# A change to a kernel

A Trainium2 kernel in raw Bass for eight cores. Each change is traced through the code before it is run; then its result is given, and at the end why.

## The inputs

From the reference program:

~~~python
kernel_name = 'mk_macaron_d1_jaxref_2048_02b817'
def setup_inputs(seed: int = 0):
    np.random.seed(seed)
    _w = jnp.asarray
    def _L0_attn_setup():
        import jax, jax.numpy as jnp
        import numpy as np
        HIDDEN = 2048
        NUM_HEADS = 16
        HEAD_DIM = 128
        WINDOW = 1024
        ROPE_THETA = 10000.0
        B, L = (1, 4096)
        def _apply_rotary(x, cos, sin):
            d2 = x.shape[-1] // 2
            x1, x2 = (x[..., :d2], x[..., d2:])
            return jnp.concatenate([x1 * cos - x2 * sin, x2 * cos + x1 * sin], axis=-1)
        key = jax.random.key(seed)
        k0, k1, k2, k3, k4 = jax.random.split(key, 5)
        s = 1.0 / np.sqrt(HIDDEN)
        return {'hidden_states': jax.random.normal(k0, (B, L, HIDDEN), dtype=jnp.float32), 'wq': jax.random.normal(k1, (HIDDEN, NUM_HEADS * HEAD_DIM), dtype=jnp.float32) * s, 'wk': jax.random.normal(k2, (HIDDEN, NUM_HEADS * HEAD_DIM), dtype=jnp.float32) * s, 'wv': jax.random.normal(k3, (HIDDEN, NUM_HEADS * HEAD_DIM), dtype=jnp.float32) * s, 'wo': jax.random.normal(k4, (NUM_HEADS * HEAD_DIM, HIDDEN), dtype=jnp.float32) * s}
    _L0_attn_in = _L0_attn_setup()
    def _L0_ffn_setup():
        import jax, jax.numpy as jnp
        import numpy as np
        TOP_K = 2
        SCALING = 32.0 / 16.0
        key = jax.random.key(seed)
        k1, k2, k3, k4 = jax.random.split(key, 4)
        B, S, D = (4, 2048, 2048)
        E, R = (8, 16)
        x = jax.random.normal(k1, (B, S, D), dtype=jnp.float32)
        gate_w = jax.random.normal(k2, (E, D), dtype=jnp.float32) * 0.02
        lora_A = jax.random.normal(k3, (E, R, D), dtype=jnp.float32) * 0.02
        lora_B = jax.random.normal(k4, (E, D, R), dtype=jnp.float32) * 0.02
        return {'x': x, 'gate_w': gate_w, 'lora_A': lora_A, 'lora_B': lora_B}
    _L0_ffn_in = _L0_ffn_setup()
    _d = {
        "L0_attn_hidden_states": _L0_attn_in["hidden_states"],
        "L0_attn_wq": _L0_attn_in["wq"],
        "L0_attn_wk": _L0_attn_in["wk"],
        "L0_attn_wv": _L0_attn_in["wv"],
        "L0_attn_wo": _L0_attn_in["wo"],
        "L0_ffn_gate_w": _L0_ffn_in["gate_w"],
        "L0_ffn_lora_A": _L0_ffn_in["lora_A"],
        "L0_ffn_lora_B": _L0_ffn_in["lora_B"],
    }
    _x0 = _d["L0_attn_hidden_states"]
    _d["L0_attn_hidden_states"] = jax.random.normal(jax.random.fold_in(jax.random.key(seed), 1), (4, 4096, 2048), dtype=_x0.dtype)
    del _x0
    return _d
~~~

## The kernel

This version passes the check below. Parts that the changes do not touch are left out, as marked.

~~~python
import numpy as np
import ml_dtypes
import concourse.bass as bass
import concourse.mybir as mybir
from concourse.bass_utils import run_bass_kernel_spmd
from concourse.bass import AP
from collections import namedtuple
from contextlib import ExitStack
F32 = mybir.dt.float32
BF16 = mybir.dt.bfloat16
U8 = mybir.dt.uint8
U32 = mybir.dt.uint32
AX = mybir.AxisListType.X
ALU = mybir.AluOpType
AF = mybir.ActivationFunctionType
BSZ, SEQ, D = 4, 4096, 2048
NH, HD, WIN = 16, 128, 1024
NCH = 16
SCALE_Q = float(128.0 ** -0.5)
NEG = -1.0e30
ER = 128
GAW = 8 + ER
G = 5
RING = 16
PTB = 6
PTW = 1152
KTB = 11
MAXT, MAXQ = 22, 18
Role = namedtuple("Role", "NT OFF NQ")
ROLES = (Role(18, 0, 18), Role(22, 8, 14))
FIRST = (0, 18)
def own_rows(core):
    r = core % 2
    return core // 2, FIRST[r] * 128, ROLES[r].NQ * 128
def bf(x):
    return np.asarray(x, dtype=ml_dtypes.bfloat16)
def _rope_columns(positions, ntiles):
    inv = 1.0 / (10000.0 ** (np.arange(0, HD, 2, dtype=np.float64) / HD))
    fr = inv[:, None] * np.asarray(positions, np.float64)[None, :]
    c, s = np.cos(fr), np.sin(fr)
    t = lambda v: v.reshape(128, ntiles, 128).transpose(1, 0, 2)
    return np.concatenate([t(np.concatenate([c, c])), t(np.concatenate([s, -s]))], axis=2)
def _host_prepare(x, wq, wk, wv, wo, gate_w, lora_A, lora_B):
# ... lines 44 to 58 left out
    for b in range(BSZ):
        for r in range(2):
            R = ROLES[r]
# ... lines 62 to 68 left out
SEMS = (
# ... lines 70 to 88 left out
class Kern:
    def __init__(self, nc, ctx):
        self.nc = nc
        dt = lambda n, s, d, k: nc.dram_tensor(n, s, d, kind=k).ap()
# ... lines 93 to 114 left out
        sb = lambda n, s, d: ctx.enter_context(nc.sbuf_tensor(n, s, d))
# ... lines 116 to 140 left out
        self.xw = [self.w1[:, 20480 + 4096 * j:24576 + 4096 * j].bitcast(F32) for j in range(3)]
        self.pT = [v(PTW * j, PTW) for j in range(PTB)]
        self.p = [v(20480, 1024), v(21504, 1024), v(6912, 1024)]
        self.xk = [self.xu[0][:, 512 * j:512 * j + 512].bitcast(BF16) for j in range(2)]
        self.xv = [self.xu[0][:, 1024 + 512 * j:1536 + 512 * j].bitcast(BF16) for j in range(2)]
        self.wqs = [self.xu[0][:], self.xu[1][:], v(12288, 4096).bitcast(F32)]
        self.q2T = [v(7936 + 512 * j, 512) for j in range(2)]
        self.o1T = [v(8960 + 512 * j, 512) for j in range(2)]
        self.ys = [v(7936 + 1024 * j, 1024).bitcast(F32) for j in range(2)]
        self.yl = self.ys + [v(20480 + 1024 * j, 1024).bitcast(F32) for j in range(2)]
        self.yl += [v(1024 * j, 1024).bitcast(F32) for j in range(4)]
        self.unTB = [v(10240, 2048), v(12288, 2048), self.xu[1][:, 1024:2048].bitcast(BF16)]
        self.oT = self.unTB[0:2]
        self.qT = [v(14336 + 1024 * j, 1024) for j in range(2)]
        self.q_sb = [v(16384 + 512 * j, 512) for j in range(2)]
        self.qt = [v(9984, 256), v(17408, 256), v(17664, 256)]
        self.x3 = v(16384, 2048)
        self.x3T = v(18432, 2048)
        self.o_sb = [v(22528 + 512 * j, 512) for j in range(3)]
        self.eps = sb("eps_sb", [128, 1], F32)
        self.stat = two("stat", [128, 24], F32)
        self.mv = two("mv", [128, 2], F32)
        self.lnv = two("lnv", [128, 1], F32)
        self.warm = sb("warm", [128, 1], F32)
        self.rstd = two("rstd", [128, 1], F32)
        self.nmr = sb("nmr", [128, 1], F32)
        self.top = sb("top", [128, 8], F32)
        self.nt0 = sb("nt0", [128, 1], F32)
        self.gden = sb("gden", [128, 1], F32)
        self.grd = sb("grd", [128, 1], F32)
        self.p8 = sb("p8", [128, 8], F32)
        self.pm8 = sb("pm8", [128, 8], F32)
        self.g_sb = sb("g_sb", [128, GAW], F32)
        self.ch = sb("ch", [128, ER], BF16)
        self.chT = sb("chT", [128, 128], BF16)
        self.nm = sb("nm", [128, 4], F32)
        self.sums = sb("sums", [128, 16], F32)
        self.rcp = sb("rcp", [128, 16], F32)
        self.ps = ctx.enter_context(nc.psum_tensor("ps_all", [128, 4096], F32))
        self.S = Sems(*[ctx.enter_context(nc.semaphore(n)) for n in SEMS])
        S = self.S
        self.ld_x = (S.ld_x0, S.ld_x1)
        self.ld_xw = (S.ld_x2, S.ld_x3, S.ld_x4)
        self.ld_wv = (S.ld_wv0, S.ld_wv1, S.ld_wv2, S.ld_wv3)
        self.ld_wk = (S.ld_wk0, S.ld_wk1, S.ld_wk2, S.ld_wk3)
        self.ld_wq = (S.ld_wq0, S.ld_wq1, S.ld_wq2)
        self.cast_q = (S.cast_qa, S.cast_qd)
        self.ld_wo = (S.ld_wo0, S.ld_wo1, S.ld_wo2, S.ld_wo3)
        self.ld_un = (S.ld_un0, S.ld_un1, S.ld_un2)
        self.ld_u = (S.ld_u0, S.ld_u1)
        self.ld_k = (S.ld_k0, S.ld_k1, S.ld_k2, S.ld_k3)
        self.ld_v = (S.ld_v0, S.ld_v1, S.ld_v2, S.ld_v3)
        self.st_k = (S.st_k0, S.st_k1, S.st_k2)
        self.st_v = (S.st_v0, S.st_v1, S.st_v2, S.st_v3)
        self.sf_k = (S.sf_k0, S.sf_k1, S.sf_k2)
        self.sf_v = (S.sf_v0, S.sf_v1, S.sf_v2, S.sf_v3, S.sf_v4, S.sf_v5, S.sf_v6, S.sf_v7)
        self.sf_un = (S.sf_un0, S.sf_un1, S.sf_un2, S.sf_un3, S.sf_un4)
        self.ld_c = (S.ld_c0, S.ld_c1)
        self.st_un = (S.st_un0, S.st_un1, S.st_un2, S.st_un3, S.st_un4)
        self.st_y = (S.st_y0, S.st_y1)
        self.st_q = (S.st_q0, S.st_q1)
        self.ld_qs = (S.ld_qs0, S.ld_qs1)
        self.ld_os = (S.ld_os0, S.ld_os1)
        self.st_o = (S.st_o0, S.st_o1)
        self.ld_kt = (S.ld_kt0, S.ld_kt1)
        self.ld_qt = (S.ld_qt0, S.ld_qt1, S.ld_qt2)
    def x(self, f):
        return self.xw[f - 2] if 2 <= f < G else self.xu[f % 2][:]
    def x_landed(self, e, f):
        if 2 <= f < G:
            e.wait_ge(self.ld_xw[f - 2], 16)
        elif f < 2:
            e.wait_ge(self.ld_x[f], 16)
        else:
            e.wait_ge(self.ld_x[f % 2], 16 * (f // 2 - 1 + f % 2))
    def bank(self, b, c0=0, c1=512):
        return self.ps[:, b * 512 + c0:b * 512 + c1]
    def keys(self, beside, m, n, h):
        if m not in beside:
            return self.ring_k(m, n, h)
        a = self.xk[beside.index(m)][:, h * 128:h * 128 + 128]
        return AP(a.tensor, a.offset, [list(a.ap[0]), [1024, n], [1, 128]])
    def values(self, beside, m, h):
        if m not in beside:
            return self.ring_v(m, h)
        return self.xv[beside.index(m)][:, h * 128:h * 128 + 128]
    def ring_k(self, m, n, h):
        a = self.w2[:, (m % RING) * 1024 + h * 128:(m % RING) * 1024 + h * 128 + 128]
        return AP(a.tensor, a.offset, [list(a.ap[0]), [1024, n], [1, 128]])
    def ring_v(self, m, h):
        o = (RING + m % RING) * 1024 + h * 128
        return self.w2[:, o:o + 128]
    def w(self, t, qd, c):
        return t[:, qd * 8192 + c * 512:qd * 8192 + c * 512 + 512]
class Count:
    def __init__(self, sem):
        self.sem, self.n = sem, 0
    def inc(self, inst):
        self.n += 1
        inst.then_inc(self.sem, 1)
    def last(self, e):
        e.wait_ge(self.sem, self.n)
VSTAGES = (
    ((), ((0, 0),), (), ()),
    ((), ((1, 0),), ((0, 1),), ()),
    (((1, 1),), ((2, 0),), ((2, 1),), ((0, 2), (1, 2))),
    (((2, 2),), ((3, 0),), ((3, 1),), ((3, 2), (0, 3))),
    (((1, 3),), ((4, 0), (2, 3), (4, 1)), ((3, 3),), ((4, 2), (4, 3))),
)
VFIRST = tuple(u for stage in VSTAGES for place in stage for u in place)
def k_order(t, qd):
    return G * qd + t if t < G else 4 * t + qd
def k_before(t, qd):
    return (t - 1, qd) if t else (G - 1, qd - 1)
def k_unit(R, t, qd):
    if t < G:
        return 4 * G + k_order(t, qd)
    if t < R.NT - 4:
        return 8 * t + qd
    return 8 * (R.NT - 4) + 4 * (t - (R.NT - 4)) + qd
def v_unit(R, t, qd):
    if t < G:
        return VFIRST.index((t, qd))
    if t < R.NT - 4:
        return 8 * t + 4 + qd
    return 8 * (R.NT - 4) + 16 + 4 * qd + (t - (R.NT - 4))
def v_order(R, t, qd):
    if t < G:
        return VFIRST.index((t, qd))
    if t < R.NT - 4:
        return 4 * t + qd
    return 4 * (R.NT - 4) + 4 * qd + (t - (R.NT - 4))
def gate_bank(f):
    return 5 if f < G else 6
def kv_bank(r):
    return r % 3 if r < 4 * G else (0, 1, 2, 5)[r % 4]
def count(n, d, k):
    return len(range(d, n, k))
def k_stored(e, K, d, n):
    own = count(4 * G, d, 3)
    e.wait_ge(K.sf_k[d], 16 * min(n, own))
    if n > own:
        e.wait_ge(K.st_k[d], 16 * (n - own))
def v_stored(e, K, d, n):
    for b in (d, d + 4):
        e.wait_ge(K.sf_v[b], 16 * count(4 * G, b, 8))
    if n > G:
        e.wait_ge(K.st_v[d], 16 * (n - G))
def c_stored(e, K, R, n):
    own = max(0, G - R.OFF)
    if own:
        e.wait_ge(K.S.sf_c, 16 * min(n, own))
    if n > own:
        e.wait_ge(K.S.st_c, 16 * (n - own))
def un_stored(e, K, R, f):
    n = len([j for j in range(R.OFF, f + 1) if j % G == f % G])
    own = 1 if f % G >= R.OFF else 0
    if n and own:
        e.wait_ge(K.sf_un[f % G], 16)
    if n > own:
        e.wait_ge(K.st_un[f % G], 16 * (n - own))
def tx(f):
    return 2 * f if f in (0, G) else 2 * f - 1
def tu(R, f):
    return 2 * f + 1 if f in (G - 1, R.NT - 1) else 2 * f + 2
def ln1(f):
    return 2 * f if f else 1
def ln2(R, f):
    return 2 * f + 3 if f < R.NT - 1 else 2 * R.NT
def masked(R, a):
    b1 = max(0, min(a, R.NQ) - max(0, 8 - R.OFF))
    b2 = max(0, a - R.NQ - max(0, 8 - R.OFF))
    return 8 * (b1 + b2)
def y_place(K, R, n):
    j, s = divmod(n, 4)
    if j < R.NQ - 2:
        return K.ys[s % 2], n // 2
    if j == R.NQ - 2:
        return K.yl[s], n // 2 if s < 2 else 0
    return K.yl[4 + s], 0
def tile_of(R, a):
    ph, i = divmod(a, R.NQ)
    e = i + R.OFF
    full = e >= 8
    kv = list(range(e - 7, e + 1)) if full else list(range(0, e + 1))
    return ph, e, kv, full
def last_use(R, m):
    ph, t = divmod(m, R.NT)
    return ph * R.NQ + min(t + 8, R.NT - 1) - R.OFF
def p_by_dve(R, n):
    return n < 8 * R.NQ and n % 2 == 1
def p_evicted(e, K, R, n):
    d = len([m for m in range(n + 1) if p_by_dve(R, m)])
    if n + 1 > d:
        e.wait_ge(K.S.p_eva, n + 1 - d)
    if d:
        e.wait_ge(K.S.p_evd, d)
def o_left(e, K, quad):
    e.wait_ge(K.S.ot_ev, quad + 1)
def pe_gate(e, K, F, bank, xnT):
    S = K.S
    for c in range(NCH):
        i = e.matmul(K.bank(bank, 0, GAW), xnT[:, c * 128:(c + 1) * 128],
                     K.gA_sb[:, c * GAW:(c + 1) * GAW], start=(c == 0), stop=(c == NCH - 1))
    i.then_inc(S.g_mm, 1)
def pe_c(e, K, F, bank):
    S = K.S
    e.wait_ge(S.g_ch, F + 1)
    e.matmul(K.bank(bank, 256, 384), K.ch[:], K.id_sb[:],
             start=True, stop=True).then_inc(S.c_mm, 1)
def pe_y(e, K, s, bank):
    e.matmul(K.bank(bank), K.chT[:], K.bs_sb[:, s * 512:(s + 1) * 512],
             start=True, stop=True).then_inc(K.S.y_mm, 1)
def pe_gate_a(e, K, f):
    S = K.S
    e.wait_ge(S.ld_ga, 16)
    e.wait_ge(S.x_ev, 4 * tx(f) + 4)
    if f < G and f >= 1:
        e.wait_ge(S.g_ch, f)
    if f >= G:
        e.wait_ge(S.y_add, 4 * f)
    pe_gate(e, K, f, gate_bank(f), K.xnT)
def pe_c_a(e, K, f):
    if 1 <= f < G:
        e.wait_ge(K.S.c_ev, f)
    pe_c(e, K, f, gate_bank(f))
def pe_t(e, K, n, half, src, ln):
    S = K.S
    e.wait_ge(S.ln_ap, ln)
    for m in range(4 * n + 2 * half, 4 * n + 2 * half + 2):
        if m >= 2:
            e.wait_ge(S.x_ev, m - 1)
        for c in range(4):
            o = (4 * (m - 4 * n) + c) * 128
            i = e.matmul(K.bank(3 + m % 2, c * 128, c * 128 + 128), src[:, o:o + 128], K.id_sb[:],
                         start=True, stop=True)
        i.then_inc(S.x_mm, 1)
def pe_tx(e, K, f, half):
    pe_t(e, K, tx(f), half, K.xn[0], ln1(f))
def pe_tu(e, K, R, f, half):
    if f >= G:
        last = k_unit(R, f - G, 3) if f < 2 * G else v_unit(R, f - G, 3)
        e.wait_ge(K.S.kv_mm, last + 1)
    pe_t(e, K, tu(R, f), half, K.xn[1], ln2(R, f))
def pe_ya(e, K, f, s):
    S = K.S
    if s == 0:
        e.wait_ge(S.ld_bs, 16)
        e.wait_ge(S.c_ev, f + 1)
        if f >= 1:
            e.wait_ge(S.y_add, 4 * f)
    if s >= 2:
        e.wait_ge(S.y_add, 4 * f + s - 1)
    pe_y(e, K, s, 7 - s % 2)
def pe_unit_free(e, K, R, r, t):
    S = K.S
    e.wait_ge(S.x_ev, 4 * tu(R, t) + 4)
    if 3 <= r < 4 * G + 2:
        e.wait_ge(S.kv_ev, r - 2 if r < 4 * G else r - 1)
    elif r >= 4 * G + 2:
        e.wait_ge(S.kv_ev, r - 3)
def pe_k(e, K, R, t, qd):
    r = k_unit(R, t, qd)
    if t == 0:
        e.wait_ge(K.ld_wk[qd], 64)
    pe_unit_free(e, K, R, r, t)
    for n in range(4 * NCH):
        hh, c = divmod(n, NCH)
        i = e.matmul(K.bank(kv_bank(r), hh * 128, hh * 128 + 128),
                     K.w(K.w1, qd, c)[:, hh * 128:hh * 128 + 128],
                     K.unT[t % G][:, c * 128:(c + 1) * 128], start=(c == 0), stop=(c == NCH - 1))
    i.then_inc(K.S.kv_mm, 1)
def pe_v(e, K, R, t, qd, c0=0, c1=NCH):
    if t == 0 and c0 == 0:
        e.wait_ge(K.ld_wv[qd], 64)
    r = v_unit(R, t, qd)
    if c0 == 0:
        pe_unit_free(e, K, R, r, t)
    for c in range(c0, c1):
        i = e.matmul(K.bank(kv_bank(r)), K.unT[t % G][:, c * 128:(c + 1) * 128], K.w(K.w2, qd, c),
                     start=(c == 0), stop=(c == NCH - 1))
    if c1 == NCH:
        i.then_inc(K.S.kv_mm, 1)
def pe_phase_a(e, K, R):
    S = K.S
    e.wait_ge(S.ld_id, 16)
    for half in range(2):
        pe_tx(e, K, 0, half)
    pe_gate_a(e, K, 0)
    pe_c_a(e, K, 0)
    pe_ya(e, K, 0, 0)
    pe_ya(e, K, 0, 1)
    for half in range(2):
        pe_tx(e, K, 1, half)
    pe_ya(e, K, 0, 2)
    pe_ya(e, K, 0, 3)
    pe_gate_a(e, K, 1)
    for d in range(G):
        f, (u, v, w, z) = d + 1, VSTAGES[d]
        if f < G:
            pe_c_a(e, K, f)
        pe_tu(e, K, R, d, 0)
        for t, qd in u:
            pe_v(e, K, R, t, qd)
        pe_tu(e, K, R, d, 1)
        if f < G:
            pe_ya(e, K, f, 0)
            pe_ya(e, K, f, 1)
        for t, qd in v:
            pe_v(e, K, R, t, qd)
        if f < G:
            pe_ya(e, K, f, 2)
        if f + 1 < G:
            pe_tx(e, K, f + 1, 0)
        if f < G:
            pe_ya(e, K, f, 3)
        if f + 1 < G:
            pe_tx(e, K, f + 1, 1)
        for t, qd in w:
            pe_v(e, K, R, t, qd, 0, 6)
        if f + 1 < G:
            pe_gate_a(e, K, f + 1)
        for t, qd in w:
            pe_v(e, K, R, t, qd, 6, NCH)
        for t, qd in z:
            pe_v(e, K, R, t, qd)
    for half in range(2):
        pe_tx(e, K, G, half)
    for qd in range(4):
        f = G + qd // 2
        for t in range(G):
            if qd % 2 == 0 and t == 0:
                pe_gate_a(e, K, f)
            if qd % 2 == 0 and t == 1:
                pe_c_a(e, K, f)
            if qd % 2 == 0 and t >= 2:
                pe_ya(e, K, f, t - 2)
            pe_k(e, K, R, t, qd)
            if qd % 2 == 0 and t == 4:
                pe_ya(e, K, f, 3)
            if qd == 1 and t in (0, 1):
                pe_tx(e, K, G + 1, t)
            if qd == 3 and t in (1, 2):
                pe_tu(e, K, R, G, t - 1)
            if qd == 3 and t in (3, 4):
                pe_tx(e, K, G + 2, t - 3)
    for t in range(G, R.NT):
        f = t + 2
        if f < R.NT:
            pe_gate_a(e, K, f)
        pe_k(e, K, R, t, 0)
        if f < R.NT:
            pe_c_a(e, K, f)
        if t + 1 < R.NT:
            pe_tu(e, K, R, t + 1, 0)
        for qd in range(1, 4):
            pe_k(e, K, R, t, qd)
            if qd == 1 and t + 1 < R.NT:
                pe_tu(e, K, R, t + 1, 1)
            if qd >= 2 and f + 1 < R.NT:
                pe_tx(e, K, f + 1, qd - 2)
            if f < R.NT:
                pe_ya(e, K, f, qd - 1)
        if t < R.NT - 4:
            pe_v(e, K, R, t, 0)
        if f < R.NT:
            pe_ya(e, K, f, 3)
        if t < R.NT - 4:
            for qd in range(1, 4):
                pe_v(e, K, R, t, qd)
    for qd in range(4):
        for t in range(R.NT - 4, R.NT):
            pe_v(e, K, R, t, qd)
def q_order(R, i, k):
    if k < 2:
        return 4 * i - 2 + k if i else k
    return 4 * i + k + 2 if i < R.NQ - 1 else 4 * i + k
def q_left(R, j):
    return q_order(R, max(i for i in range(R.NQ) if i % 3 == j), 3) + 1
def pe_q(e, K, R, i, k, c0, c1):
    S = K.S
# ... lines 522 to 536 left out
def region_free(e, K, R, n):
    e.wait_ge(K.S.a_exp, min(n, 16 * R.NQ))
def region(K, n):
    return K.ps[:, (n % 2) * 1024:(n % 2) * 1024 + 1024]
def beside_p(K, R, j, n):
    c0 = 512 if j < R.NQ - 1 else 0
    return region(K, n + 1)[:, c0:1024]
def pe_scores(e, K, R, a, h):
    S = K.S
# ... lines 546 to 596 left out
def pe_av(e, K, R, a, pr):
    S = K.S
# ... lines 599 to 608 left out
    for h in (2 * pr, 2 * pr + 1):
# ... lines 610 to 613 left out
        for b in range(len(kv)):
            if full and b == len(kv) - 1:
                e.wait_ge(S.pm, 2 * (masked(R, a) + h + 1))
            x = e.matmul(out, pT[:, b * 128:(b + 1) * 128], K.values(beside, base + kv[b], h),
                         start=(b == 0), stop=(not full and b == len(kv) - 1))
        if full:
            x = e.matmul(out, pT[:, 1024:1152], K.ring_v(base + et - 8, h),
                         start=False, stop=True)
    x.then_inc(S.av_mm, 1)
def pe_p(e, K, R, n):
    S = K.S
    if not 0 <= n < 16 * R.NQ:
        return
    e.wait_ge(S.a_exp, n + 1)
    out, p = region(K, n)[:, 0:512].bitcast(BF16), K.p[n % 3]
    for b in range(len(tile_of(R, n // 8)[2])):
        m = e.transpose(out[:, b * 128:(b + 1) * 128], p[:, b * 128:(b + 1) * 128], K.id_sb[:])
    m.then_inc(S.p_mm, 1)
def pe_ot(e, K, R, quad, n):
    S = K.S
    if quad < 0:
        return
    e.wait_ge(S.av_ev, quad + 1)
    region_free(e, K, R, n)
    out, o = region(K, n + 1)[:, 512:1024].bitcast(BF16), K.o_sb[quad % 3]
    for b in range(4):
        m = e.transpose(out[:, b * 128:(b + 1) * 128], o[:, b * 128:(b + 1) * 128], K.id_sb[:])
    m.then_inc(S.ot_mm, 1)
def pe_phase_b1(e, K, R):
    S = K.S
# ... lines 644 to 648 left out
    for a in range(R.NQ):
        q = a + 1 < R.NQ
        for h in range(8):
# ... lines 652 to 658 left out
            if q:
                pe_q(e, K, R, a + 1 - h // 4, h // 2, c1, c2)
            if not q and h < 2:
                pe_q(e, K, R, a, h + 2, 0, 64)
            if h in (1, 3) and a >= 1:
# ... lines 664 to 666 left out
def pe_o(e, K, R, i, qd, c0, c1):
    S = K.S
# ... lines 669 to 688 left out
def pe_x3(e, K, R, j, x, n):
    S = K.S
# ... lines 691 to 704 left out
def pe_gate_b(e, K, R, j, n):
    S = K.S
    region_free(e, K, R, n)
    e.wait_ge(S.x3_ev, 2 * j + 2)
    out = beside_p(K, R, j, n)[:, 0:GAW]
    for c in range(NCH):
        i = e.matmul(out, K.x3T[:, c * 128:(c + 1) * 128],
                     K.gA_sb[:, c * GAW:(c + 1) * GAW], start=(c == 0), stop=(c == NCH - 1))
    i.then_inc(S.g_mm, 1)
def pe_gate_last(e, K, R, n):
    S = K.S
    j = R.NQ - 1
    out = region(K, n + 1)[:, 0:GAW]
    for k, c in enumerate((8, 9, 10, 11, 12, 13, 14, 15, 0, 1, 2, 3, 4, 5, 6, 7)):
        if k in (0, 8):
            e.wait_ge(S.x3_ev, 2 * j + 1 + k // 8)
        if k in (4, 12):
            e.wait_ge(S.x3_evd, 1 + k // 8)
        i = e.matmul(out, K.x3T[:, c * 128:(c + 1) * 128],
                     K.gA_sb[:, c * GAW:(c + 1) * GAW], start=(k == 0), stop=(k == NCH - 1))
    i.then_inc(S.g_mm, 1)
def pe_c_b(e, K, R, j, n):
    S = K.S
    region_free(e, K, R, n)
    e.wait_ge(S.g_ch, R.NT + j + 1)
    e.matmul(beside_p(K, R, j, n)[:, 0:128], K.ch[:], K.id_sb[:],
             start=True, stop=True).then_inc(S.c_mm, 1)
def pe_y_b(e, K, R, j, s):
    S = K.S
    n = 4 * j + s
    if s == 0:
        e.wait_ge(S.c_ev, R.NT + j + 1)
    e.wait_ge(S.o_add, min(n + 8, 4 * R.NQ))
    if n >= 2:
        e.wait_ge(S.y_add, 4 * R.NT + n - 1)
    pe_y(e, K, s, 6 - s % 2)
O_STEPS = ((0, 6, 13), (13, 14, 16), (0, 4, 9), (9, 12, 16), (0, 4, 9), (9, 12, 16))
def pe_phase_b2(e, K, R):
    S = K.S
# ... lines 744 to 791 left out
def dve_bn(e, K, L, xu, q):
    e.bn_stats(K.stat[L % 2][:, 6 * q:6 * q + 6],
               xu[:, q * 512:(q + 1) * 512]).then_inc(K.S.ln_st, 1)
def dve_aggr(e, K, L):
    S = K.S
    e.wait_ge(S.ln_st, 4 * L + 4)
    e.bn_aggr(K.mv[L % 2][:], K.stat[L % 2][:]).then_inc(S.ln_var, 1)
def dve_apply(e, K, L, xu, out):
    e.wait_ge(K.S.ln_rstd, L + 1)
    e.tensor_scalar(out, xu, K.mv[L % 2][:, 0:1], K.rstd[L % 2][:, 0:1],
                    ALU.subtract, ALU.mult).then_inc(K.S.ln_ap, 1)
def dve_stats1(e, K, f):
    K.x_landed(e, f)
    for q in range(4):
        dve_bn(e, K, ln1(f) - 1, K.x(f), q)
    dve_aggr(e, K, ln1(f) - 1)
def dve_apply1(e, K, f):
    S = K.S
    if f >= 1:
        e.wait_ge(S.x_mm, 4 * tx(f - 1) + 4)
    dve_apply(e, K, ln1(f) - 1, K.x(f), K.xn[0])
def dve_ln1(e, K, f):
    dve_stats1(e, K, f)
    dve_apply1(e, K, f)
def dve_apply2(e, K, R, f):
    S = K.S
    if f >= 1:
        e.wait_ge(S.x_mm, 4 * tu(R, f - 1) + 4)
    dve_apply(e, K, ln2(R, f) - 1, K.x(f), K.xn[1])
def dve_ln2(e, K, R, f):
    dve_aggr(e, K, ln2(R, f) - 1)
    dve_apply2(e, K, R, f)
def dve_top(e, K, own, lg):
    own.inc(e.max(K.top[:], lg))
    own.last(e)
    e.tensor_single_scalar(K.nt0[:], K.top[:, 0:1], -1.0, ALU.mult).then_inc(K.S.g_top, 1)
def dve_gates(e, K, own, F, lg, hh):
    S = K.S
    e.wait_ge(S.g_ex, F + 1)
    own.inc(e.scalar_tensor_tensor(K.pm8[:], lg, K.top[:, 1:2], K.p8[:], ALU.is_ge, ALU.mult,
                                   accum_out=K.gden[:, 0:1]))
    own.last(e)
    own.inc(e.reciprocal(K.grd[:], K.gden[:]))
    own.last(e)
    if F >= 1:
        e.wait_ge(S.c_mm, F)
    c8 = K.pm8[:]
    cbc = AP(c8.tensor, c8.offset, [list(c8.ap[0]), [1, 8], [0, 16]])
    e.scalar_tensor_tensor(K.ch[:].rearrange("p (x r) -> p x r", x=8),
                           hh.rearrange("p (x r) -> p x r", x=8), K.grd[:, 0:1], cbc,
                           ALU.mult, ALU.mult).then_inc(S.g_ch, 1)
def dve_top_a(e, K, own, f):
    e.wait_ge(K.S.g_mm, f + 1)
    dve_top(e, K, own, K.bank(gate_bank(f), 0, 8))
def dve_ch_a(e, K, own, f):
    dve_gates(e, K, own, f, K.bank(gate_bank(f), 0, 8), K.bank(gate_bank(f), 8, GAW))
def dve_gates_a(e, K, own, f):
    dve_top_a(e, K, own, f)
    dve_ch_a(e, K, own, f)
def dve_y(e, K, R, f, s):
    S = K.S
    e.wait_ge(S.y_mm, 4 * f + s + 1)
    x = K.x(f)[:, s * 512:(s + 1) * 512]
    e.tensor_add(x, x, K.bank(7 - s % 2)).then_inc(S.y_add, 1)
    e.wait_ge(S.y_add, 4 * f + s + 1)
    dve_bn(e, K, ln2(R, f) - 1, K.x(f), s)
def dve_y_out(e, K, R, j, s):
    S = K.S
    F, n = R.NT + j, 4 * j + s
    e.wait_ge(S.y_mm, 4 * F + s + 1)
    out, before = y_place(K, R, n)
    if before:
        e.wait_ge(K.st_y[n % 2], 16 * before)
    e.tensor_add(out, K.xu[j % 2][:, s * 512:(s + 1) * 512],
                 K.bank(6 - s % 2)).then_inc(S.y_add, 1)
def dve_rope(e, K, r, src, table, out):
    S = K.S
    ta, tb = K.rt_a[r % 2], K.rt_b[r % 2]
    h4 = lambda v: v.rearrange("p (h t) -> p h t", h=4)
    def heads(lo, hi, c0):
        a = table[lo:hi, c0:c0 + 128]
        return AP(a.tensor, a.offset, [list(a.ap[0]), [0, 4], [1, 128]])
    e.tensor_tensor(h4(ta), h4(src), heads(0, 128, 0), ALU.mult).then_inc(S.rope_t, 1)
    e.tensor_tensor(h4(tb[0:64, :]), h4(src[64:128, :]), heads(64, 128, 128),
                    ALU.mult).then_inc(S.rope_t, 1)
    e.tensor_tensor(h4(tb[64:128, :]), h4(src[0:64, :]), heads(0, 64, 128),
                    ALU.mult).then_inc(S.rope_t, 1)
    e.wait_ge(S.rope_t, 3 * r + 3)
    e.tensor_tensor(out, ta, tb, ALU.add).then_inc(S.rope, 1)
def dve_rope_k(e, K, R, t, qd):
    r = k_order(t, qd)
    if t < G:
        e.wait_ge(K.S.ld_tab, 16 * G)
    else:
        e.wait_ge(K.ld_kt[t % 2], 16 * ((t - G) // 2 + 1))
    if r >= 3:
        k_stored(e, K, r % 3, r // 3)
    e.wait_ge(K.S.kv_ev, k_unit(R, t, qd) + 1)
    dve_rope(e, K, r, K.k_sb[r % 4], K.kt[t % KTB], K.kT[r % 3])
WQBUF = (0, 1, 2, 0, 1, 2, 0, 1, 2, 0, 1, 0, 1, 0, 1, 0)
def wq_before(j):
    same = [i for i in range(j) if WQBUF[i] == WQBUF[j]]
    return same[-1] if same else None
def cast_wq(e, K, R, j):
    qd, g = divmod(j, 4)
    b = WQBUF[j]
    e.wait_ge(K.S.kv_mm, k_unit(R, R.NT - 1, 3) + 1)
    e.wait_ge(K.ld_wq[b], 16 * len([i for i in range(j + 1) if WQBUF[i] == b]))
    return K.w1[:, qd * 8192 + g * 2048:qd * 8192 + g * 2048 + 2048], K.wqs[b]
def dve_phase_a(e, K, R, own):
    dve_ln1(e, K, 0)
    dve_stats1(e, K, 1)
    dve_gates_a(e, K, own, 0)
    dve_apply1(e, K, 1)
    for f in range(G):
        dve_y(e, K, R, f, 0)
        if f >= 1:
            dve_apply1(e, K, f + 1)
        for s in range(1, 4):
            dve_y(e, K, R, f, s)
        dve_aggr(e, K, ln2(R, f) - 1)
        if f + 1 < G:
            dve_top_a(e, K, own, f + 1)
        dve_apply2(e, K, R, f)
        if f + 1 < G:
            dve_ch_a(e, K, own, f + 1)
            dve_stats1(e, K, f + 2)
    for qd in range(4):
        f = G + qd // 2
        for t in range(G):
            if qd % 2 == 0 and t == 0:
                dve_gates_a(e, K, own, f)
                dve_ln1(e, K, f + 1)
            if qd % 2 == 0 and t >= 2:
                dve_y(e, K, R, f, t - 2)
            dve_rope_k(e, K, R, t, qd)
            if qd % 2 == 0 and t == 4:
                dve_y(e, K, R, f, 3)
                dve_aggr(e, K, ln2(R, f) - 1)
                if f == G:
                    dve_apply2(e, K, R, f)
            if qd == 3 and t == 1:
                dve_apply2(e, K, R, f)
    for t in range(G, R.NT):
        f = t + 2
        if f < R.NT:
            dve_gates_a(e, K, own, f)
            if f + 1 < R.NT:
                dve_ln1(e, K, f + 1)
        dve_rope_k(e, K, R, t, 0)
        for qd in range(1, 4):
            dve_rope_k(e, K, R, t, qd)
            if f < R.NT:
                dve_y(e, K, R, f, qd - 1)
        if f < R.NT:
            dve_y(e, K, R, f, 3)
            dve_ln2(e, K, R, f)
    for j in range(1, NCH, 2):
        out, src = cast_wq(e, K, R, j)
        e.tensor_copy(out, src).then_inc(K.S.cast_qd, 1)
def dve_rope_q(e, K, R, i, k):
    S = K.S
    g = q_order(R, i, k)
    r = 4 * R.NT + g
    if k == 0:
        e.wait_ge(K.ld_qt[i % 3], 16 * (i // 3 + 1))
        if i >= 2:
            e.wait_ge(S.s_mm, 8 * (i - 1))
    if k >= 2 and i >= 1:
        e.wait_ge(K.st_q[k - 2], 16 * i)
    e.wait_ge(S.q_ev, g + 1)
    dve_rope(e, K, r, K.q_sb[g % 2], K.qt[i % 3],
             K.q2T[k - 2] if k >= 2 else K.qT[i % 2][:, k * 512:(k + 1) * 512])
def dve_max(e, K, R, a, h):
    S = K.S
    ph, et, kv, full = tile_of(R, a)
    n = 8 * a + h
    e.wait_ge(S.s_mm, n + 1)
    reg = K.ps[:, (n % 2) * 1024:(n % 2) * 1024 + 1024]
    if full:
        m = masked(R, a) + h
        e.copy_predicated(reg[:, 896:1024], K.sel_sb[:],
                          K.bank(4, (n % 4) * 128, (n % 4) * 128 + 128)).then_inc(S.a_sel, 1)
        e.wait_ge(S.a_sel, m + 1)
    e.reduce_max(K.nm[:, n % 4:n % 4 + 1], reg[:, 0:128 * len(kv)], axis=AX,
                 negate=True).then_inc(S.a_max, 1)
def dve_rcp(e, K, quad):
    S = K.S
    c = 4 * (quad % 4)
    e.wait_ge(S.a_exp, 4 * quad + 4)
    e.reciprocal(K.rcp[:, c:c + 4], K.sums[:, c:c + 4]).then_inc(S.a_rcp, 1)
def dve_p(e, K, R, n):
    S = K.S
    if n < 0 or not p_by_dve(R, n):
        return
    w = 128 * len(tile_of(R, n // 8)[2])
    pT = p_place(e, K, R, n)
    e.wait_ge(S.p_mm, n + 1)
    e.tensor_copy(pT[:, 0:w], region(K, n)[:, 0:512].bitcast(BF16)[:, 0:w]).then_inc(S.p_evd, 1)
def dve_phase_b1(e, K, R):
    for k in range(2):
        dve_rope_q(e, K, R, 0, k)
    for a in range(R.NQ):
        q = a + 1 < R.NQ
        for h in range(8):
            dve_max(e, K, R, a, h)
            dve_p(e, K, R, 8 * a + h - 1)
            if h == 0 and a >= 1:
                dve_rope_q(e, K, R, a - 1, 3)
            if h in (2, 4, 6) and q:
                dve_rope_q(e, K, R, a + 1 - h // 6, h // 2 - 1)
            if h in (1, 3) and not q:
                dve_rope_q(e, K, R, a, h // 2 + 2)
            if h == 3 and a >= 1:
                dve_rcp(e, K, 2 * a - 1)
            if h == 7:
                dve_rcp(e, K, 2 * a)
def dve_o(e, K, R, i, qd):
    S = K.S
    g = 4 * i + qd
    if i < 2 and qd == 0:
        for sem in K.cast_q:
            e.wait_ge(sem, 8)
    if i >= 2:
        e.wait_ge(S.y_add, 4 * R.NT + g - 7)
    e.wait_ge(S.o_mm, g + 1)
    e.wait_ge(K.ld_u[g % 2], 16 * (g // 2 + 1))
    xu = K.xu[i % 2]
    e.tensor_add(xu[:, qd * 512:(qd + 1) * 512], K.uq[g % 2],
                 K.bank(5 + g % 2)).then_inc(S.o_add, 1)
    e.wait_ge(S.o_add, g + 1)
    dve_bn(e, K, 2 * R.NT + i, xu, qd)
def dve_ln3(e, K, R, j):
    S = K.S
    L = 2 * R.NT + j
    e.wait_ge(S.ln_st, 4 * L + 4)
    e.bn_aggr(K.mv[L % 2][:], K.stat[L % 2][:]).then_inc(S.ln_ag, 1)
    e.wait_ge(S.ln_ag, j + 1)
    e.tensor_single_scalar(K.mv[L % 2][:, 0:1], K.mv[L % 2][:, 0:1], -1.0,
                           ALU.mult).then_inc(S.ln_var, 1)
def dve_ln3_last(e, K, R):
    S = K.S
    j = R.NQ - 1
    L = 2 * R.NT + j
    e.wait_ge(S.ln_nm, j + 1)
    e.wait_ge(S.x3_mm, 2 * j)
    e.tensor_scalar(K.x3[:, 1024:2048], K.xu[j % 2][:, 1024:2048], K.rstd[L % 2][:, 0:1],
                    K.nmr[:, 0:1], ALU.mult, ALU.add).then_inc(S.x3_apd, 1)
def dve_x3_last(e, K, R, x, n):
    S = K.S
    j = R.NQ - 1
    e.wait_ge(S.x3_mm, 2 * j + 2 - x)
    e.wait_ge(S.g_mm, R.NT + j)
    e.tensor_copy(K.x3T[:, x * 1024 + 512:x * 1024 + 1024],
                  region(K, n + 1)[:, 512:1024]).then_inc(S.x3_evd, 1)
def dve_phase_b2(e, K, R, own):
    S = K.S
    for i in range(R.NQ + 4):
        a = R.NQ + i
        att = i < R.NQ
        o2 = 0 <= i - 2 < R.NQ
        y4, f3 = 0 <= i - 4 < R.NQ, 0 <= i - 3 < R.NQ
        for h in range(8):
            if att:
                dve_max(e, K, R, a, h)
            dve_p(e, K, R, 8 * a + h - 1)
            if h == 3 and i <= R.NQ:
                dve_rcp(e, K, 2 * a - 1)
            if h in (1, 3, 5) and y4 and i != R.NQ + 2:
                dve_y_out(e, K, R, i - 4, h // 2 + 1)
            if h == 7 and f3:
                dve_y_out(e, K, R, i - 3, 0)
            if h == 7 and att:
                dve_rcp(e, K, 2 * a)
            if h < 2 and i == R.NQ + 2:
                dve_x3_last(e, K, R, 1 - h, 8 * a + h)
            if h == 1 and i == R.NQ + 2:
                dve_y_out(e, K, R, R.NQ - 2, 2)
                dve_y_out(e, K, R, R.NQ - 2, 3)
            if h == 3 and i == R.NQ + 2:
                e.wait_ge(S.g_mm, R.NT + R.NQ)
                dve_top(e, K, own, region(K, 8 * a + 3)[:, 0:8])
            elif h == 3 and f3:
                e.wait_ge(S.g_cp, i - 2)
                dve_top(e, K, own, K.g_sb[:, 0:8])
            if h in (0, 1, 3, 5) and o2:
                dve_o(e, K, R, i - 2, (h + 1) // 2)
            if h == 4 and i == R.NQ + 2:
                lg = region(K, 8 * a + 3)
                dve_gates(e, K, own, R.NT + R.NQ - 1, lg[:, 0:8], lg[:, 8:GAW])
            elif h == 4 and f3:
                dve_gates(e, K, own, R.NT + i - 3, K.g_sb[:, 0:8], K.g_sb[:, 8:GAW])
            if h == 5 and o2:
                dve_ln3(e, K, R, i - 2)
            if h == 7 and i == R.NQ + 1:
                dve_y_out(e, K, R, R.NQ - 2, 1)
                dve_ln3_last(e, K, R)
def act_rstd(e, K, L):
    S = K.S
    e.wait_ge(S.ln_var, L + 1)
    e.activation(K.lnv[L % 2][:], K.mv[L % 2][:, 1:2], AF.Ln,
                 bias=K.eps[:, 0:1]).then_inc(S.ln_as, 1)
    e.wait_ge(S.ln_as, L + 1)
    e.activation(K.rstd[L % 2][:], K.lnv[L % 2][:, 0:1], AF.Exp,
                 scale=-0.5).then_inc(S.ln_rstd, 1)
def act_gex(e, K, F, lg):
    S = K.S
    e.wait_ge(S.g_top, F + 1)
    if F >= 1:
        e.wait_ge(S.g_ch, F)
    e.activation(K.p8[:], lg, AF.Exp, bias=K.nt0[:, 0:1]).then_inc(S.g_ex, 1)
def act_c(e, K, R, F, src):
    S = K.S
    e.wait_ge(S.c_mm, F + 1)
    if F >= 1:
        e.wait_ge(S.y_mm, 4 * F)
    if min(F, R.NT) > R.OFF:
        c_stored(e, K, R, min(F, R.NT) - R.OFF)
    e.activation(K.chT[:], src, AF.Copy).then_inc(S.c_ev, 1)
def act_k(e, K, R, t, qd):
    S = K.S
    r, o = k_unit(R, t, qd), k_order(t, qd)
    if o >= 4:
        e.wait_ge(S.rope, o - 3)
    else:
        e.wait_ge(K.sf_v[4 + o], 16 * count(4 * G, 4 + o, 8))
    e.wait_ge(S.kv_mm, r + 1)
    e.activation(K.k_sb[o % 4], K.bank(kv_bank(r)), AF.Copy).then_inc(S.kv_ev, 1)
def v_place(K, t, o):
    if t < G:
        return (K.v_sb + K.k_sb)[o % 8]
    return K.v_sb[o % 4]
def act_v(e, K, R, t, qd):
    S = K.S
    r, o = v_unit(R, t, qd), v_order(R, t, qd)
    if t >= G:
        v_stored(e, K, o % 4, o // 4)
    elif o >= 8:
        e.wait_ge(K.sf_v[o % 8], 16 * (o // 8))
    e.wait_ge(S.kv_mm, r + 1)
    e.activation(v_place(K, t, o), K.bank(kv_bank(r)), AF.Copy).then_inc(S.kv_ev, 1)
def act_t(e, K, n, half, out):
    S = K.S
    for q in (2 * half, 2 * half + 1):
        e.wait_ge(S.x_mm, 4 * n + q + 1)
        e.activation(out[:, q * 512:(q + 1) * 512], K.bank(3 + q % 2), AF.Copy).then_inc(S.x_ev, 1)
def act_tx(e, K, f, *halves):
    if f >= 1:
        e.wait_ge(K.S.g_mm, f)
    for half in halves or range(2):
        act_t(e, K, tx(f), half, K.xnT)
def act_tu(e, K, R, f, half):
    if f >= G and f - G >= R.OFF:
        un_stored(e, K, R, f - G)
    act_t(e, K, tu(R, f), half, K.unT[f % G])
def act_gex_a(e, K, f):
    act_gex(e, K, f, K.bank(gate_bank(f), 0, 8))
def act_c_a(e, K, R, f):
    act_c(e, K, R, f, K.bank(gate_bank(f), 256, 384))
def act_first(e, K):
    e.wait_ge(K.S.eps, 1)
    e.activation(K.warm[:], K.eps[:], AF.Ln)
def act_phase_a(e, K, R):
    S = K.S
    act_rstd(e, K, 0)
    act_tx(e, K, 0)
    act_rstd(e, K, 1)
    act_gex_a(e, K, 0)
    act_c_a(e, K, R, 0)
    act_tx(e, K, 1)
    act_rstd(e, K, ln2(R, 0) - 1)
    act_gex_a(e, K, 1)
    for d in range(G):
        f, (u, v, w, z) = d + 1, VSTAGES[d]
        if f < G:
            act_c_a(e, K, R, f)
        act_t(e, K, tu(R, d), 0, K.unT[d])
        for t, qd in u:
            act_v(e, K, R, t, qd)
        act_t(e, K, tu(R, d), 1, K.unT[d])
        if f < G:
            act_rstd(e, K, ln1(f + 1) - 1)
        for t, qd in v:
            act_v(e, K, R, t, qd)
        if f + 1 < G:
            act_tx(e, K, f + 1)
        if f < G:
            act_rstd(e, K, ln2(R, f) - 1)
        if f + 1 < G:
            act_gex_a(e, K, f + 1)
        for t, qd in w + z:
            act_v(e, K, R, t, qd)
    act_tx(e, K, G)
    for qd in range(4):
        f = G + qd // 2
        for t in range(G):
            if qd % 2 == 0 and t == 0:
                act_gex_a(e, K, f)
            if qd % 2 == 0 and t == 1:
                act_c_a(e, K, R, f)
                act_rstd(e, K, ln1(f + 1) - 1)
            act_k(e, K, R, t, qd)
            if qd % 2 == 0 and t == 4:
                act_rstd(e, K, ln2(R, f) - 1)
            if qd == 1 and t in (0, 1):
                act_tx(e, K, G + 1, t)
            if qd == 3 and t in (1, 2):
                act_tu(e, K, R, G, t - 1)
            if qd == 3 and t in (3, 4):
                act_tx(e, K, G + 2, t - 3)
    for t in range(G, R.NT):
        f = t + 2
        if f < R.NT:
            act_gex_a(e, K, f)
        act_k(e, K, R, t, 0)
        if f < R.NT:
            act_c_a(e, K, R, f)
            if f + 1 < R.NT:
                act_rstd(e, K, ln1(f + 1) - 1)
        if t + 1 < R.NT:
            act_tu(e, K, R, t + 1, 0)
        for qd in range(1, 4):
            act_k(e, K, R, t, qd)
            if qd == 1 and t + 1 < R.NT:
                act_tu(e, K, R, t + 1, 1)
            if qd >= 2 and f + 1 < R.NT:
                act_tx(e, K, f + 1, qd - 2)
        if t < R.NT - 4:
            act_v(e, K, R, t, 0)
        if f < R.NT:
            act_rstd(e, K, ln2(R, f) - 1)
        if t < R.NT - 4:
            for qd in range(1, 4):
                act_v(e, K, R, t, qd)
    for qd in range(4):
        for j in range(4):
            act_v(e, K, R, R.NT - 4 + j, qd)
            if j % 2 == 1:
                out, src = cast_wq(e, K, R, 4 * qd + j - 1)
                e.activation(out, src, AF.Copy).then_inc(S.cast_qa, 1)
def act_q(e, K, R, i, k):
    S = K.S
    g = q_order(R, i, k)
    if g >= 2:
        e.wait_ge(S.rope, 4 * R.NT + g - 1)
    else:
        e.wait_ge(S.rope, 4 * R.NT)
    e.wait_ge(S.q_mm, g + 1)
    e.activation(K.q_sb[g % 2], K.bank(5 + g % 2), AF.Copy, scale=SCALE_Q).then_inc(S.q_ev, 1)
def act_exp(e, K, R, a, h):
    S = K.S
    ph, et, kv, full = tile_of(R, a)
    n, w = 8 * a + h, 128 * len(kv)
    e.wait_ge(S.a_max, n + 1)
    if n >= 3:
        e.wait_ge(S.p_mm, n - 2)
    e.activation(K.p[n % 3][:, 0:w], K.ps[:, (n % 2) * 1024:(n % 2) * 1024 + w], AF.Exp,
                 bias=K.nm[:, n % 4:n % 4 + 1],
                 accum_out=K.sums[:, n % 16:n % 16 + 1]).then_inc(S.a_exp, 1)
def p_place(e, K, R, n):
    if n >= PTB:
        e.wait_ge(K.S.av_mm, (n - PTB) // 2 + 1)
    return K.pT[n % PTB]
def act_p(e, K, R, n):
    S = K.S
    if not 0 <= n < 16 * R.NQ or p_by_dve(R, n):
        return
    w = 128 * len(tile_of(R, n // 8)[2])
    pT = p_place(e, K, R, n)
    e.wait_ge(S.p_mm, n + 1)
    e.activation(pT[:, 0:w], region(K, n)[:, 0:512].bitcast(BF16)[:, 0:w],
                 AF.Copy).then_inc(S.p_eva, 1)
def act_ot(e, K, R, quad, n):
    S = K.S
# ... lines 1266 to 1282 left out
def act_av(e, K, R, quad):
    S = K.S
# ... lines 1285 to 1295 left out
def act_phase_b1(e, K, R):
# ... lines 1297 to 1300 left out
    for a in range(R.NQ):
        q = a + 1 < R.NQ
        for h in range(8):
# ... lines 1304 to 1307 left out
            if h % 2 == 1 and q:
                act_q(e, K, R, a + 1 - h // 4, h // 2)
            if h < 2 and not q:
                act_q(e, K, R, a, h + 2)
            if h == 3 and a >= 1:
# ... lines 1313 to 1315 left out
def act_nm3(e, K, R, j):
    S = K.S
    L = 2 * R.NT + j
    act_rstd(e, K, L)
    e.wait_ge(S.ln_rstd, L + 1)
    if j >= 1:
        e.wait_ge(S.x3_ap, 2 * j)
    e.activation(K.nmr[:], K.mv[L % 2][:, 0:1], AF.Copy,
                 scale=K.rstd[L % 2][:, 0:1]).then_inc(S.ln_nm, 1)
def act_ln3(e, K, R, j, x):
    S = K.S
    L = 2 * R.NT + j
    e.wait_ge(S.ln_nm, j + 1)
    if j >= 1:
        e.wait_ge(S.x3_mm, 2 * j)
    c0 = 1024 * x
    e.activation(K.x3[:, c0:c0 + 1024], K.xu[j % 2][:, c0:c0 + 1024], AF.Identity,
                 bias=K.nmr[:, 0:1], scale=K.rstd[L % 2][:, 0:1]).then_inc(S.x3_ap, 1)
def act_x3(e, K, R, j, x, n):
    S = K.S
    e.wait_ge(S.x3_mm, 2 * j + x + 1)
    if j >= 1:
        e.wait_ge(S.g_mm, R.NT + j)
    e.activation(K.x3T[:, x * 1024:(x + 1) * 1024],
                 region(K, n + 1)[:, 512:1024].bitcast(BF16), AF.Copy).then_inc(S.x3_ev, 1)
def act_x3_last(e, K, R, x, n):
    S = K.S
    j = R.NQ - 1
    e.wait_ge(S.x3_mm, 2 * j + 2 - x)
    e.wait_ge(S.g_mm, R.NT + j)
    e.activation(K.x3T[:, x * 1024:x * 1024 + 512], region(K, n + 1)[:, 0:512],
                 AF.Copy).then_inc(S.x3_ev, 1)
def act_phase_b2(e, K, R):
    S = K.S
# ... lines 1350 to 1384 left out
def cast_piece(e, K, j):
    qd, g = divmod(j, 4)
    e.dma_start(out=K.wob[qd][:, g * 4:(g + 1) * 4, :],
                in_=K.wod[g * 512:(g + 1) * 512, qd * 512:(qd + 1) * 512].rearrange(
                    "(c p) w -> p c w", p=128)).then_inc(K.S.cast_o, 16)
def load_w(e, dst, src, qd, g, sem):
    o = qd * 8192 + g * 2048
    e.dma_start(out=dst[:, o:o + 2048].rearrange("p (c w) -> p c w", c=4),
                in_=src[g * 512:(g + 1) * 512, qd * 512:(qd + 1) * 512].rearrange(
                    "(c p) w -> p c w", p=128)).then_inc(sem, 16)
def load_wo(e, K, R, n):
    j, x = divmod(n, 4)
    if n == 0:
        e.wait_ge(K.S.cast_o, 256)
    if x == 0:
        e.wait_ge(K.S.q_mm, q_order(R, R.NQ - 1, j) + 1)
    o = j * 8192 + x * 2048
    e.dma_start(out=K.w1[:, o:o + 2048].rearrange("p (c w) -> p c w", c=4),
                in_=K.wob[j][:, x * 4:(x + 1) * 4, :]).then_inc(K.ld_wo[j], 16)
def st_k(e, K, t, qd, sem):
    o = k_order(t, qd)
    e.wait_ge(K.S.rope, o + 1)
    e.dma_start(out=K.kTd[t][:, qd * 512:(qd + 1) * 512], in_=K.kT[o % 3]).then_inc(sem[o % 3], 16)
def st_v(e, K, R, t, qd, sem):
    o = v_order(R, t, qd)
    e.wait_ge(K.S.kv_ev, v_unit(R, t, qd) + 1)
    e.dma_start(out=K.vs[t][:, qd * 512:(qd + 1) * 512], in_=v_place(K, t, o)).then_inc(sem[o % len(sem)], 16)
def st_c(e, K, R, f, sem):
    if f >= R.OFF:
        e.wait_ge(K.S.c_ev, f + 1)
        e.dma_start(out=K.cTd[f - R.OFF], in_=K.chT[:]).then_inc(sem, 16)
def st_un(e, K, R, f, sem):
    if f >= R.OFF:
        e.wait_ge(K.S.x_ev, 4 * tu(R, f) + 4)
        e.dma_start(out=K.unTs[f - R.OFF], in_=K.unT[f % G]).then_inc(sem[f % G], 16)
def pool_first(e, K):
    S = K.S
# ... lines 1422 to 1432 left out
def pool_phase_a(e, K, R):
    S = K.S
# ... lines 1435 to 1477 left out
def pool_k_load(e, K, R, m):
    S = K.S
# ... lines 1480 to 1492 left out
def pool_v_load(e, K, R, m):
    S = K.S
# ... lines 1495 to 1510 left out
def pool_mask(e, K, R, n):
    S = K.S
    a, h = divmod(n, 8)
    ph, et, kv, full = tile_of(R, a)
    p_evicted(e, K, R, n)
    if full:
        pT = K.pT[n % PTB]
        e.tensor_tensor(pT[:, 1024:1152], pT[:, 896:1024], K.mwt_sb[:], ALU.mult).then_inc(S.pm, 1)
        e.tensor_tensor(pT[:, 896:1024], pT[:, 896:1024], K.mct_sb[:], ALU.mult).then_inc(S.pm, 1)
def pool_st_q(e, K, R, i, qd):
    e.wait_ge(K.S.rope, 4 * R.NT + q_order(R, i, qd) + 1)
    e.dma_start(out=K.qTd[i][:, (qd - 2) * 512:(qd - 1) * 512],
                in_=K.q2T[qd - 2]).then_inc(K.st_q[qd - 2], 16)
def pool_st_o(e, K, quad):
    o_left(e, K, quad)
    i, j = divmod(quad, 2)
    e.dma_start(out=K.oTd[i][:, j * 512:(j + 1) * 512], in_=K.o1T[j]).then_inc(K.st_o[j], 16)
def pool_qT(e, K, R, i):
    S = K.S
    a = R.NQ + i
    e.wait_ge(S.s_mm, 8 * (a - 1))
    e.wait_ge(S.st_q0, 16 * (i + 1))
    e.wait_ge(S.st_q1, 16 * (i + 1))
    e.dma_start(out=K.qT[a % 2], in_=K.qTd[i]).then_inc(K.ld_qs[i % 2], 16)
def release(R, m):
    return last_use(R, m - RING) if m >= RING else -1
def ring_loads(R):
    m, plan, most = R.OFF + 2, [], 2 if R.OFF else 1
    for a in range(2 * R.NQ):
        b = a + 2
        need = R.OFF + b if b < R.NQ else R.NT + R.OFF + b - R.NQ
        now = []
        while m < 2 * R.NT and release(R, m) < a and (len(now) < most or m <= need):
            now.append(m)
            m += 1
        plan.append(now)
    return plan
def late(R):
    return [m for m in range(R.NT, R.NT + R.OFF + 1) if release(R, m) == R.NQ - 1]
def pool_tmp(e, K, R):
    S = K.S
    for sem in K.cast_q:
        e.wait_ge(sem, 8)
    for j, m in enumerate(late(R)):
        t = m - R.NT
        e.dma_start(out=K.xk[j], in_=K.kTd[t][:, 1024:2048]).then_inc(S.ld_tmp, 16)
        e.dma_start(out=K.xv[j], in_=K.vs[t][:, 1024:2048]).then_inc(S.ld_tmp, 16)
def pool_phase_b1(e, K, R):
    S = K.S
# ... lines 1560 to 1588 left out
def pool_st_y(e, K, R, i, s):
    n = 4 * i + s
    e.wait_ge(K.S.y_add, 4 * (R.NT + i) + s + 1)
    e.dma_start(out=K.yd[i][:, s * 512:(s + 1) * 512], in_=y_place(K, R, n)[0]).then_inc(K.st_y[n % 2], 16)
def pool_oT(e, K, R, i):
    S = K.S
    if i >= 2:
        e.wait_ge(S.o_mm, 4 * (i - 1))
    else:
        e.wait_ge(S.q_mm, q_left(R, i))
    e.wait_ge(S.st_o0, 16 * (i + 1))
    e.wait_ge(S.st_o1, 16 * (i + 1))
    e.dma_start(out=K.oT[i % 2][:, 0:1024], in_=K.oTd[i]).then_inc(K.ld_os[i % 2], 16)
def pool_phase_b2(e, K, R):
    S = K.S
# ... lines 1604 to 1632 left out
def sp_kt(e, K, R, t):
    S = K.S
    if KTB <= t < R.NT:
        e.wait_ge(S.rope, k_order(t - KTB, 3) + 1)
    if t < G:
        e.dma_start(out=K.kt[t], in_=K.qtd[t]).then_inc(S.ld_tab, 16)
    elif t < R.NT:
        if t >= G + 2:
            e.wait_ge(K.ld_kt[t % 2], 16 * ((t - G) // 2))
        e.dma_start(out=K.kt[t % KTB], in_=K.qtd[t]).then_inc(K.ld_kt[t % 2], 16)
def sp_x(e, K, R, f):
    if f < 2:
        e.wait_ge(K.S.ln_ap, ln2(R, f))
        e.dma_start(out=K.xu[f][:], in_=K.xd[6 - f]).then_inc(K.ld_x[f], 16)
    elif f + 2 < R.NT:
        e.wait_ge(K.S.ln_ap, ln2(R, f))
        e.dma_start(out=K.x(f), in_=K.xd[f + 2]).then_inc(K.ld_x[f % 2], 16)
def sp_xw(e, K, f):
    e.dma_start(out=K.x(f), in_=K.xd[f]).then_inc(K.ld_xw[f - 2], 16)
def sp_first(e, K):
    S = K.S
    e.dma_start(out=K.xu[0][:], in_=K.xd[0]).then_inc(S.ld_x0, 16)
    e.dma_start(out=K.id_sb[:], in_=K.idd[:]).then_inc(S.ld_id, 16)
    e.dma_start(out=K.xu[1][:], in_=K.xd[1]).then_inc(S.ld_x1, 16)
def sp_phase_a(e, K, R):
    S = K.S
# ... lines 1659 to 1701 left out
def sp_wq(e, K, R, j):
    S = K.S
    i, b = wq_before(j), WQBUF[j]
    if i is not None:
        e.wait_ge(K.cast_q[i % 2], i // 2 + 1)
    elif b < 2:
# ... lines 1708 to 1715 left out
def sp_un_load(e, K, R, i):
    S = K.S
# ... lines 1718 to 1728 left out
def sp_qt(e, K, R, i):
    S = K.S
    if i == 0:
        for f in range(R.NT - G, R.NT):
            un_stored(e, K, R, f)
    elif i >= 3:
        e.wait_ge(S.rope, 4 * R.NT + q_order(R, i - 3, 3) + 1)
    else:
        e.wait_ge(S.rope, 4 * R.NT)
    e.dma_start(out=K.qt[i % 3], in_=K.qtd[R.OFF + i]).then_inc(K.ld_qt[i % 3], 16)
def sp_phase_b1(e, K, R):
    S = K.S
# ... lines 1741 to 1754 left out
def sp_u(e, K, R, i, s):
    S = K.S
    g = 4 * i + s
    if g == 0:
        e.wait_ge(S.rope, 4 * R.NT + 4 * R.NQ)
    if g >= 2:
        e.wait_ge(S.o_add, g - 1)
    e.dma_start(out=K.uq[g % 2],
                in_=K.xd[R.OFF + i][:, s * 512:(s + 1) * 512]).then_inc(K.ld_u[g % 2], 16)
def sp_cu(e, K, R, i):
    S = K.S
    if i < 2:
        e.wait_ge(S.rope, 4 * R.NT + 4 * R.NQ)
        c_stored(e, K, R, R.NQ)
    else:
        e.wait_ge(S.o_mm, 4 * (i - 1))
    e.dma_start(out=K.cu[i % 2], in_=K.cTd[i]).then_inc(K.ld_c[i % 2], 16)
def sp_phase_b2(e, K, R):
    S = K.S
# ... lines 1774 to 1789 left out
def each_role(e, K, program):
    v = e.value_load(K.roled[0:1, 0:1])
    with e.If(v == 0):
        program(ROLES[0])
    with e.Else():
        program(ROLES[1])
def build():
    nc = bass.Bass("TRN2", target_bir_lowering=False)
    with ExitStack() as ctx:
        K = Kern(nc, ctx)
        blk = ctx.enter_context(nc.Block())
        @blk.tensor
        def _(e):
            def program(R):
                pe_phase_a(e, K, R)
                pe_phase_b1(e, K, R)
                pe_phase_b2(e, K, R)
            each_role(e, K, program)
        @blk.vector
        def _(e):
            def program(R):
                own = Count(K.S.g_dv)
                dve_phase_a(e, K, R, own)
                dve_phase_b1(e, K, R)
                dve_phase_b2(e, K, R, own)
            each_role(e, K, program)
        @blk.scalar
        def _(e):
            def program(R):
                act_phase_a(e, K, R)
                act_phase_b1(e, K, R)
                act_phase_b2(e, K, R)
            act_first(e, K)
            each_role(e, K, program)
        @blk.gpsimd
        def _(e):
            def program(R):
                pool_phase_a(e, K, R)
                pool_phase_b1(e, K, R)
                pool_phase_b2(e, K, R)
            pool_first(e, K)
            each_role(e, K, program)
        @blk.sync
        def _(e):
            def program(R):
                sp_phase_a(e, K, R)
                sp_phase_b1(e, K, R)
                sp_phase_b2(e, K, R)
            sp_first(e, K)
            each_role(e, K, program)
# ... lines 1840 to 1854 left out
~~~

## The check

Each version is built for the chip and then run in the instruction-level simulator with its race detector on. The run must end, and the outputs must be finite and agree with the reference within bounds. A version can fail by a data race, a semaphore race, a deadlock, NaN or inf, wrong values, a read of memory that it has not written, or a refusal by the build. The simulator fills memory that was never written with NaN and refuses most reads of bytes that still belong to an earlier tile.

## Change 1, to the kernel above

~~~diff
--- before.py
+++ after.py
@@ -328,7 +328,7 @@
     ph, t = divmod(m, R.NT)
     return ph * R.NQ + min(t + 8, R.NT - 1) - R.OFF
 def p_by_dve(R, n):
-    return n < 8 * R.NQ and n % 2 == 1
+    return n % 2 == 1
 def p_evicted(e, K, R, n):
     d = len([m for m in range(n + 1) if p_by_dve(R, m)])
     if n + 1 > d:
@@ -982,7 +982,7 @@
     e.reciprocal(K.rcp[:, c:c + 4], K.sums[:, c:c + 4]).then_inc(S.a_rcp, 1)
 def dve_p(e, K, R, n):
     S = K.S
-    if n < 0 or not p_by_dve(R, n):
+    if not 0 <= n < 16 * R.NQ or not p_by_dve(R, n):
         return
     w = 128 * len(tile_of(R, n // 8)[2])
     pT = p_place(e, K, R, n)
@@ -1054,13 +1054,13 @@
         for h in range(8):
             if att:
                 dve_max(e, K, R, a, h)
-            dve_p(e, K, R, 8 * a + h - 1)
             if h == 3 and i <= R.NQ:
                 dve_rcp(e, K, 2 * a - 1)
             if h in (1, 3, 5) and y4 and i != R.NQ + 2:
                 dve_y_out(e, K, R, i - 4, h // 2 + 1)
             if h == 7 and f3:
                 dve_y_out(e, K, R, i - 3, 0)
+            dve_p(e, K, R, 8 * a + h - 1)
             if h == 7 and att:
                 dve_rcp(e, K, 2 * a)
             if h < 2 and i == R.NQ + 2:
~~~

### Trace

1. Hunk 1 makes `p_by_dve` true for every odd n; it steers `dve_p`, `act_p` and `p_evicted` (p_eva, p_evd, `pT` slots, regions 0 and 1 of PSUM). Hunk 2 adds the bound `0 <= n < 16 * R.NQ` to `dve_p`. Hunk 3 moves the `dve_p` call in `dve_phase_b2` below two `dve_y_out` calls and the h == 3 `dve_rcp`.

2. Counting. Is each strip evicted exactly once? `act_p` returns when `p_by_dve(R, n)`, `dve_p` returns when it is false. For NQ = 18, n runs 0..287; the first half is n < 144. At n = 144: d = 72 odd numbers, so `p_eva` is awaited at 73. ACT's evens 0..144 are 73. At n = 145: d = 73, p_eva 73. At n = 287: 144 and 144. Each semaphore has one in-order producer, so counts name strips uniquely. `p_evicted` calls the same predicate, so `pool_mask` follows the new split.

3. The range. Is the last odd strip reached, and does the tail overrun? Loop i goes to NQ + 3. At i = NQ, h = 0: a = 2·NQ = 36, n = 8·36 − 1 = 287, below 288, and it is evicted. At i = NQ, h = 2: n = 289, returned by the new bound. Without that bound `tile_of` would have been asked for phase 2. At i = 0, h = 0: n = 8·18 − 1 = 143, which was DVE's before too.

4. The move. Which trips does it change? `dve_p` acts only for odd 8a + h − 1, so h even. The two `dve_y_out` calls and the `dve_rcp` it moved past fire at h = 1, 3, 5, 7. At those h the argument is even and the call returns. On each effective trip the call follows `dve_max` exactly as before; the move is inert.

5. Buffers. `dve_p` writes `pT[n % 6]`. Could an earlier AV matmul still read it? `p_place` waits `av_mm >= (n − 6)//2 + 1`; n = 145 gives 70, so pair 69 (strips 138, 139) is done. Slot 145 % 6 = 1 and 139 % 6 = 1: the right pair. Pool masked strip 139 before that pair: `pe_av` waits `S.pm` up to 2·(masked + h + 1). The slot closes there.

6. PSUM banks. DVE reads columns 0:512 of region n % 2, bank 2·(n % 2). While it reads strip 145 (bank 2), `act_exp` reads region 0 for strip 146, banks 0 and 1. `beside_p` for j < NQ − 1 uses columns 512:1024 of a region, banks 1 or 3. `pe_ot` and `act_x3` also use 512:1024. `dve_o` and y use banks 5 and 6. The whole-region use, j = NQ − 1, comes at i = NQ + 2, after strip 287 has fed AV. The scores that refill bank 2 are in `pe_scores`, whose waits are left out; their form cannot be confirmed.

7. Operand legality: a BF16 read of PSUM and a BF16 write to SBUF by VectorE. The Trainium skill's PSUM page allows any read dtype at element alignment; only narrow writes into PSUM are restricted. The form is the one used for n < 144.

8. Aliases. `yl[4..7]` lie on v(0..4096), over `pT` 0 to 3, and `dve_y_out` writes them for j = NQ − 1. It waits `y_mm`, incremented on PE after all AV matmuls; MATMULs complete in program order per the TensorE page. No new overlap opens.

9. Deadlock. DVE now blocks in the second half at even h on `p_mm >= n + 1`. PE's `pe_p` needs `a_exp`, hence `dve_max(n)`, issued one trip earlier. What DVE work sits behind this block? `dve_o` at h = 0 and `dve_gates` at h = 4, plus later trips. A cycle needs PE to wait for work behind the block before `pe_p(8a + h − 1)`, at h = 0, 2, 4 or 6. `pe_c_b` waits `g_ch`, `pe_y_b` waits `o_add`; their place in `pe_phase_b2` is left out. `dve_max(8a + h + 1)` one trip later already needs scores that reuse the same region, so PE must in any case pass this eviction within about one step. ACT's place for `exp` is also left out. No printed line forms a cycle.

10. Forecast: a pass is likely. The riskiest access is DVE's read of region 1 during phase two, ordered by `p_mm` before and by `p_evicted` after. What remains is a wait cycle in the hidden PE and ACT schedules.

Verdict before the run: it passes the check (chance of passing: 77 in 100).

### Result

The version passed the check. It also gave the right result on a Trainium2 chip.

## Why change 1 passed

A near version deadlocked:

~~~text
DeadlockException: Deadlock detected!
simulate(): machine quiescent with 5 timeline(s) still parked — deadlock:
  Core 0: DVE waits for PE, PE waits for DVE.
  The program has branches, so an instruction said to be still to come may never run.
  Core 0: DVE is stuck at I-47971 (EventSemaphore, just before kernel.py:990): p_mm (Sem195) is 288 and must be >= 290. PE I-31490 (Matmult, kernel.py:630) would add 1, but comes 9505 instructions after I-21985, where PE is stuck; 223 more instructions would add to it.
[cut]
~~~

From that version to this one:

~~~diff
--- before.py
+++ after.py
@@ -983,5 +983,5 @@
 def dve_p(e, K, R, n):
     S = K.S
-    if n < 0 or not p_by_dve(R, n):
+    if not 0 <= n < 16 * R.NQ or not p_by_dve(R, n):
         return
     w = 128 * len(tile_of(R, n // 8)[2])
@@ -1055,5 +1055,4 @@
             if att:
                 dve_max(e, K, R, a, h)
-            dve_p(e, K, R, 8 * a + h - 1)
             if h == 3 and i <= R.NQ:
                 dve_rcp(e, K, 2 * a - 1)
@@ -1062,4 +1061,5 @@
             if h == 7 and f3:
                 dve_y_out(e, K, R, i - 3, 0)
+            dve_p(e, K, R, 8 * a + h - 1)
             if h == 7 and att:
                 dve_rcp(e, K, 2 * a)
~~~

The place most exposed was the tail of `dve_phase_b2`, whose loop is `for i in range(R.NQ + 4)` although strips exist only for n < 16·NQ. Before change 1, `n < 8 * R.NQ` inside `p_by_dve` kept the tail out. Change 1 removes that limit, and `if not 0 <= n < 16 * R.NQ or not p_by_dve(R, n):` replaces it.

The near version tested only `n < 0`. With NQ = 18, at i = 18 and h = 2, a = 36 and n = 8·36 + 2 − 1 = 289. The number is odd, so `dve_p` reached `e.wait_ge(S.p_mm, n + 1)`, that is 290. `pe_p` returns outside `0 <= n < 16 * R.NQ`, so p_mm ends at 288. The message gives these figures: 288, and must be >= 290.

The increment it names, with 223 more after it, makes 224 = 16·14. That likely is the other role's arm, which this core never runs. DVE parks, so its later work is never issued, and PE waits for it.

The move of the call changes nothing: `dve_p` acts only at even h, and the calls it passed fire at odd h. The deciding rule comes from the code: each wait needs increments that the same core issues, before the role branch or in its own role's program.

The trace in hindsight. Step 3 decided it: it worked out 287 as the last strip and 289 as the number returned by the new bound. It named a phase-2 `tile_of` call as the consequence; the near run shows the unmeetable wait on p_mm.

Step 4 is false in "On each effective trip the call follows `dve_max`": at i = NQ, h = 0, n = 287 is evicted while `att` is false, so no `dve_max` runs. The move stays inert.

Steps 6, 8 and 9 rested partly on the left-out `pe_scores` and `pe_phase_b2`, step 9 also on `act_phase_b2`. The pass settles the doubts of steps 6 and 9 about region reuse and a wait cycle for this check.

To carry over. When a predicate that also limited an index range is widened, run every caller's loop to its last trip, drain iterations included, and compare the awaited count with the total that the producer issues in the same role.
